# A change to a kernel

A Trainium2 kernel in raw Bass. Each change is traced through the code before it is run; then its result is given, and at the end why.

## The inputs

The reference program's inputs, by name, type and shape:

~~~text
x: float32 [64, 32, 512]
ctx_768: float32 [64, 257, 384]
L0_xattn_Wq: float32 [512, 1024]
L0_xattn_Wk: float32 [384, 1024]
L0_xattn_Wv: float32 [384, 1024]
L0_xattn_Wo: float32 [1024, 512]
L0_xattn_bo: float32 [512]
L0_attn_Wq: float32 [512, 1024]
L0_attn_Wk: float32 [512, 1024]
L0_attn_Wv: float32 [512, 1024]
L0_attn_Wo: float32 [1024, 512]
L0_attn_rel_bias_emb: float32 [32, 16]
L0_ffn_clip_x: float32 [1]
L0_ffn_clip_down: float32 [1]
L0_ffn_w_gate: float32 [1408, 512]
L0_ffn_w_up: float32 [1408, 512]
L0_ffn_w_down: float32 [512, 1408]
~~~

## The kernel

This version passes the check below. Parts that the changes do not touch are left out, as marked.

~~~python
from contextlib import ExitStack
import concourse.bass as bass
import numpy as np
from concourse import mybir
ALU = mybir.AluOpType
ACT = mybir.ActivationFunctionType
F32 = mybir.dt.float32
F32R = mybir.dt.float32r
BF16 = mybir.dt.bfloat16
I32 = mybir.dt.int32
AX_X = mybir.AxisListType.X
P = 128
EPS = 1e-5
RSQRT_SEED = 0x5F3759DF
ROUND = 1.5 * 2.0 ** 23
# ... lines 16 to 26 left out
def project_units():
    u = [(("XT", 0, i), ("s0", "s1", "t0", "t1")[i]) for i in range(4)]
    u += [(("WK", 0, c), ("q0", "q1", "o1")[c]) for c in range(3)]
    for s in range(4):
        u += [(("Q", s, j), ("o0", "o1")[j % 2]) for j in range(2)]
        u.append((("Q", s, 2), "o0"))
        if s == 0:
            u += [(("WK", 1, c), ("s0", "s1", "t0")[c]) for c in range(3)] + [(("RT",), "t1")]
        u.append((("Q", s, 3), "o1"))
        for gp in range(2):
            if gp:
                u += [(("Q", s, j), ("o0", "o1")[j % 2]) for j in range(4, 8)]
# ... lines 39 to 47 stand in the diff
            [(("PV", b, m), ("o0", "o1")[(b * 3 + m) % 2]) for m in range(3)])
def cross_units(section):
    u = []
    for b in range(4):
        u += [(("S", b, rg), ("s0", "s1", "q0", "q1")[rg]) for rg in range(4)]
        if b or section != "first":
# ... lines 54 to 118 left out
def gate_up_units(last=False):
# ... lines 120 to 133 left out
def build_kernel(nc, x, ctx_768, Wq, Wk, Wv, Wo, bo, a_Wq, a_Wk, a_Wv, a_Wo, rel_emb, clip_x, clip_down,
                 w_gate, w_up, w_down, out):
    NB, SQ, D = x.shape
    SK, DC = ctx_768.shape[1:]
    INNER = Wq.shape[1]
# ... lines 139 to 141 left out
    TILES = TOK // P
    KD, KC, KI = D // P, DC // P, INNER // P
    SKP = SK + 1
    QSCALE = 1.0 / 8.0
# ... lines 146 to 151 left out
    x_rows = x.rearrange("b s d -> (b s) d")
# ... lines 153 to 155 left out
    with ctx:
        def sem(name):
            return ctx.enter_context(nc.semaphore(name))
# ... lines 159 to 170 left out
        x_res = sb("x_res", [P, D], F32)
# ... lines 172 to 180 left out
        GROUP = 4
        GROUPS = TILES // GROUP
        WIDE = GROUP * P
        HB = 4 * KC * SQ
        raw = sb("raw", [P, 4, 4, HB], F32)
        wq_raw = nc.alloc_sbuf_tensor_at("wq_raw", [P, KD, INNER], F32, offset=PHASES)
        MIXED = sb.at
        qk = sb("qk", [P, 2, 4, KC, 4, P], F32R)
# ... lines 189 to 215 left out
        wo_raw = nc.alloc_sbuf_tensor_at("wo_raw", [P, KI, D], F32, offset=sb.at)
        wo_low = sb("wo_low", [P, KI, D], F32R)
        wo_high = sb("wo_high", [P, KI, D], F32R)
# ... lines 219 to 231 left out
        cT, c_nat, c_raw = [cT0, cT1], [c_nat0, c_nat1], [c_raw0, c_raw1]
# ... lines 233 to 301 left out
        s_wk = [sem(f"wk{r}_loaded") for r in range(2)]
        s_x0 = [sem(f"x_tile{i}_loaded") for i in range(3)]
        s_rem = sem("last_keys_loaded")
# ... lines 305 to 311 stand in the diff
        s_const = sem("constants_ready")
        s_id16 = sem("bf16_identity_ready")
        s_nat = sem("ctx_split_ready")
# ... lines 315 to 359 left out
        s_qhi = sem("qk_high_ready")
        s_qlo = sem("qk_low_ready")
        s_sub = sem("ctx_less_last_key")
        s_zero = sem("last_scores_zeroed")
# ... lines 364 to 372 left out
        s_wohi = sem("wo_high_ready")
        s_wolo = sem("wo_low_ready")
# ... lines 375 to 380 left out
        class Stage:
# ... lines 382 to 392 left out
            def before(self, b, t, section, n=0):
# ... lines 394 to 398 left out
        NONE = {b: 0 for b in BANKS}
        U1 = Stage(NONE, PLAN1)
        SPLIT1 = Stage(NONE, [(name, split_only(units), t0, turns) for name, units, t0, turns in PLAN1])
        CHUNKS = (3, 4, 4, 4)
# ... lines 403 to 416 left out
        def full(eng, place):
            b, n = place
            eng.wait_ge(filled[b], n + 1)
            return bank[b], drained[b]
# ... lines 421 to 424 left out
        def project(unit):
            return U1(unit, 0, "project")
# ... lines 427 to 445 left out
        def pe_first_q(pe):
            for i in range(GROUP):
                pe.wait_ge(copied[project(("XT", 0, i))[0]], SPLIT1(("XT", 0, i), 0, "project")[1] + 1)
# ... lines 449 to 459 left out
        def pe_group_qk(pe, s, j):
# ... lines 461 to 465 left out
            for c in range(KC):
                places = [empty(pe, project(("QK", s, j, c, par))) for par in range(2)]
                for part, moving in PARTS:
                    for par in range(2):
# ... lines 470 to 472 left out
                        if part == 1:
                            m.then_inc(places[par][1], 1)
# ... lines 475 to 488 left out
        def pe_project_all(pe):
# ... lines 490 to 492 left out
            for s in range(GROUPS):
# ... lines 494 to 501 left out
                    pe_group_q(pe, s, j)
                if s < GROUPS - 1:
# ... lines 504 to 513 stand in the diff
                m = pe.transpose(ps[:, k * P:(k + 1) * P], keys[:, k, c * P:(c + 1) * P], ident[:])
            m.then_inc(done, 1)
        def pe_ctxT(pe, t, b, section, chunks):
            if chunks[0] == 0:
                pe.wait_ge(s_sub, 4 * t + (b + 2))
            for c in chunks:
                pe_ctxT_chunk(pe, U1(("CT", b, c), t, section), c_raw[(b + 1) % 2], c)
        def wait_chunk(pe, t, b, section, c):
            if b:
                taken(pe, U1(("CT", b - 1, c), t, section))
            else:
                bk = ("t0", "t1")[c % 2]
                pe.wait_ge(drained[bk], U1.before(bk, t, section, 0 if c == 0 else 1))
        def pe_scores(pe, t, b, rg, section):
            if section == "first" and rg == 0 and b < 2:
                pe.wait_ge(s_zero, b + 1)
# ... lines 530 to 540 stand in the diff
            pe.wait_ge(s_scaled, 8 * t + 2 * b)
            pe.wait_ge(s_normed, 8 * t + 2 * b)
            for k in range(2):
                ps, done = empty(pe, U1(("PT", b, k), t, section))
                for rg in range(4):
                    m = pe.transpose(ps[:, rg * P:(rg + 1) * P], probs[(b - 1) % 2][:, rg, k * P:(k + 1) * P], ident[:])
                m.then_inc(done, 1)
        def pe_pv(pe, t, b, m, section):
            if m == 0:
                for k in range(2):
                    taken(pe, U1(("PT", b, k), t, section))
                pe.wait_ge(s_nat, 4 * t + b)
            ps, done = empty(pe, U1(("PV", b, m), t, section))
            for k in range(2):
                for part, moving in PARTS:
                    i = pe.matmul(ps[:], c_nat[(b - 1) % 2][:, part, k, m * P:(m + 1) * P], pT[:, moving, k, :],
                                  start=(k, part, moving) == (0, 0, 0), stop=(k, part) == (1, 1))
# ... lines 558 to 564 stand in the diff
            for h4 in range(4):
                for c in range(KC):
                    for par in range(2):
                        head, slot = 8 * n + 2 * h4 + par, (2 * n + par) * 4 + h4
                        i = pe.matmul(ps[64 * par:64 * par + 64, h4 * P:(h4 + 1) * P],
                                      wv[:, c, head * DH:(head + 1) * DH], oT[:, c, slot, :, :],
# ... lines 571 to 577 stand in the diff
            a, w = (aT_high, aT_low), (wo_high, wo_low)
            for k in range(KI):
                for part, moving in PARTS:
                    i = pe.matmul(ps[:], a[part][:, k, :], w[moving][:, k, :], start=(k, part, moving) == (0, 0, 0),
                                  stop=(k, part) == (KI - 1, 1))
            i.then_inc(done, 1)
        def pe_cross_tile(pe, t, section):
            begun, more = section != "first", section != "last"
            for b in range(4):
                before = begun or b > 0
                pe_scores(pe, t, b, 0, section)
                if before:
                    pe_probsT(pe, t, b, section)
# ... lines 591 to 609 stand in the diff
        def pe_cross_tail(pe):
            t, section = TILES, "tail"
            pe_probsT(pe, t, 0, section)
            pe_self_x(pe, 0, (0, 1))
            for m in range(KC):
# ... lines 615 to 620 left out
        def cols(n):
            return lambda ps: ps[:, 0:n]
        def act_high(act, place, out, in_):
            ps, _ = full(act, place)
            nc.scalar.activation(out, in_(ps), ACT.Copy).then_inc(copied[place[0]], 1)
# ... lines 626 to 633 left out
        def act_group_q(act, s, j):
            ps, _ = full(act, project(("Q", s, j)))
            nc.scalar.activation(flat(qT[:, 0, j, :, :]), ps[:], ACT.Copy,
                                 scale=QSCALE).then_inc(copied[project(("Q", s, j))[0]], 1)
        def act_group_qk(act, s, j):
            wait_slot(act, s, j)
            for c in range(KC):
                ps, free = full(act, project(("QK", s, j, c, 0)))
                nc.scalar.activation(staged[:, j % 4, :, 0, c * P:(c + 1) * P], tokens_of(ps), ACT.Copy).then_inc(free, 1)
        def act_wq_high(act, h):
            part = WQ_PARTS[h]
            act.wait_ge(s_wq[h], 16)
            nc.scalar.activation(wq[:, 0, :, part], wq_raw[:, :, part], ACT.Copy).then_inc(s_wqhi, 1)
        def act_start_weights(act, r):
# ... lines 648 to 650 left out
            if r:
                ps, free = full(act, project(("RT",)))
                nc.scalar.activation(flat(rem_all[:]), ps[:, 0:KC * NB], ACT.Copy).then_inc(free, 1)
        def act_qk_high(act, t, rg):
            act.wait_ge(s_qraw, 16 * t + 16)
            nc.scalar.activation(qk[:, 0, rg, :, :, :].rearrange("p c b (h q) -> p h (c b) q", h=4),
                                 raw[:, :, rg, :].rearrange("p h (a q) -> p h a q", q=SQ), ACT.Copy).then_inc(s_qhi, 1)
        def act_last_scalars(act, t, b, section):
            if section == "first" and b == 0:
                taken(act, project(("RT",)))
            elif b == 0:
                act.wait_ge(drained["o1"], U1.before("o1", t, section, 1))
            elif section != "first" or b > 1:
                taken(act, U1(("PV", b - 1, 2), t, section))
            batch = 4 * t
            later = rem_all[:, :, b:]
            one = later[:, :, batch:batch + 1] if isinstance(batch, int) else later[:, :, bass.ds(batch, 1)]
            nc.scalar.activation(c_last[:, b % 2, :].rearrange("p (c a) -> p c a", a=1), one, ACT.Copy).then_inc(s_last, 1)
        def act_project_all(act):
# ... lines 670 to 674 left out
            for s in range(GROUPS):
# ... lines 676 to 680 left out
                    act_group_qk(act, s, j)
                for j in range(4, 8):
                    act_group_q(act, s, j)
# ... lines 684 to 700 stand in the diff
            act_high(act, U1(("W", n), t, section), flat(aT_high[:, 4 * n:4 * n + 4, :]), cols(512))
        def act_cross_tile(act, t, section):
            begun, more = section != "first", section != "last"
            def exp(b, rg):
                bk, _ = U1(("S", b, rg), t, section)
                act.wait_ge(s_max, 16 * t + (4 * b + rg + 1))
                nc.scalar.activation(probs[b % 2][:, rg, 0:SK], bank[bk][:, 0:SK], ACT.Exp, bias=nmax[:, rg:rg + 1],
                                     accum_out=den[:, rg:rg + 1]).then_inc(drained[bk], 1)
            def scale(b, rg):
                act.wait_ge(s_rden, 16 * t + (4 * b + rg + 1))
                nc.scalar.activation(probs[b % 2][:, rg, 0:2 * P], probs[b % 2][:, rg, 0:2 * P], ACT.Copy,
# ... lines 712 to 723 stand in the diff
                scale(b, 0)
                if b == 1 and begun:
                    act_wv(act, t, 0, section)
                exp(b, 2)
                scale(b, 1)
# ... lines 729 to 734 stand in the diff
                    ctxT(b, 0)
                    ctxT(b, 1)
                act_last_scalars(act, t, b, section)
                if b == 3 and not more:
                    act_weight(act, "q")
                if b == 3 and more:
                    act_qk_high(act, t + 1, 2)
# ... lines 742 to 749 stand in the diff
                act_probsT(act, t, 0, k, section)
            act_self_x(act, 0)
            for n in range(2):
# ... lines 753 to 755 left out
        def dve_low(dve, place, split, out, high, in_):
            bk, _ = place
            dve.wait_ge(copied[bk], split[1] + 1)
            nc.vector.tensor_tensor(out, in_(bank[bk]), high.bitcast(F32), ALU.subtract).then_inc(drained[bk], 1)
        def project_low(dve, unit, out, high, in_):
            dve_low(dve, project(unit), SPLIT1(unit, 0, "project"), out, high, in_)
# ... lines 762 to 775 left out
        def dve_first_self_stats(dve, tiles):
            ch = Chain(dve, steps_before(GROUPS) + tiles.start, s_lnp)
            dve.wait_ge(s_xin, 16 * GROUPS + 16)
            for i in range(tiles.start, tiles.stop):
                ch.step(nc.vector.bn_stats(group_stats[:, i, :], x_in2[:, i, :]))
        def dve_first_self_spread(dve):
            ch = Chain(dve, steps_before(GROUPS) + GROUP, s_lnp)
            dve.wait_ge(s_lnp, steps_before(GROUPS) + GROUP)
            for i in range(GROUP):
                ch.step(nc.vector.bn_aggr(first_self[:, 2 * i:2 * i + 2], group_stats[:, i, :]))
        def pool_first_self_norm(pool):
# ... lines 787 to 789 left out
            pool.wait_ge(s_lnp, steps_before(GROUPS) + FIRST_SELF_STEPS)
# ... lines 791 to 828 left out
        def dve_group_norm(dve, s, x, out):
            for i in range(GROUP):
                nc.vector.tensor_scalar(out[:, i, :], x[:, i, :], group_ln[:, 0, i:i + 1], group_ln[:, 4, i:i + 1],
                                        ALU.subtract, ALU.mult).then_inc(s_xp, 1)
# ... lines 833 to 836 left out
        def dve_group_q(dve, s, j):
            bk, _ = project(("Q", s, j))
            dve.wait_ge(copied[bk], SPLIT1(("Q", s, j), 0, "project")[1] + 1)
            nc.vector.scalar_tensor_tensor(flat(qT[:, 1, j, :, :]), bank[bk][:], QSCALE, flat(qT[:, 0, j, :, :]).bitcast(F32),
                                           ALU.mult, ALU.subtract).then_inc(drained[bk], 1)
# ... lines 842 to 846 left out
        def dve_wq_low(dve, h):
            part = WQ_PARTS[h]
            dve.wait_ge(s_wqhi, h + 1)
            nc.vector.tensor_tensor(wq[:, 1, :, part], wq_raw[:, :, part], wq[:, 0, :, part].bitcast(F32),
                                    ALU.subtract).then_inc(s_wqlo, 1)
# ... lines 852 to 855 left out
        def dve_qk_low(dve, t, rg, section=None):
            if section:
                full(dve, U1(("S", 3, rg), t - 1, section))
            dve.wait_ge(s_qhi, 4 * t + (rg + 1))
            part = [qk[:, i, rg, :, :, :].rearrange("p c b (h q) -> p h (c b) q", h=4) for i in range(2)]
            nc.vector.tensor_tensor(part[1], raw[:, :, rg, :].rearrange("p h (a q) -> p h a q", q=SQ), part[0].bitcast(F32),
                                    ALU.subtract).then_inc(s_qlo, 1)
        def dve_project_all(dve):
# ... lines 864 to 872 left out
            for s in range(GROUPS):
# ... lines 874 to 883 left out
                for j in range(4, 8):
                    dve_group_q(dve, s, j)
                    if s < GROUPS - 1 and j == 4:
                        dve_group_rsqrt(dve, s + 1)
                    if s < GROUPS - 1 and j == 5:
                        for i in range(GROUP):
                            full(dve, project(("XT", s, i)))
                        dve_group_norm(dve, s + 1, x_in, x_nrm4)
# ... lines 892 to 910 stand in the diff
        def dve_probsT(dve, t, b, k, section):
            dve_cross_low(dve, ("PT", b, k), t, section, pT[:, 1, k, :], pT[:, 0, k, :], 512)
        def dve_wv(dve, t, n, section):
            part = slice(4 * n, 4 * n + 4)
            dve_cross_low(dve, ("W", n), t, section, flat(aT_low[:, part, :]), flat(aT_high[:, part, :]), 512)
        def dve_attended(dve, t, b, m, section):
            if m == 0:
                dve.wait_ge(s_last, 4 * t + b)
            ps, free = full(dve, U1(("PV", b, m), t, section))
            nc.vector.tensor_scalar(oT[:, m, :, (b - 1) % 4, :], ps[:].rearrange("p (s q) -> p s q", q=SQ),
                                    c_last[:, (b - 1) % 2, m:m + 1], None, ALU.add).then_inc(free, 1)
        def dve_x_out(dve, t, section):
# ... lines 923 to 925 left out
            nc.vector.tensor_tensor(x_out[:], ps[:], x_res[:], ALU.add).then_inc(free, 1)
        def dve_cross_tile(dve, t, section):
            begun, more = section != "first", section != "last"
            def row_max(b, rg):
                ps, _ = full(dve, U1(("S", b, rg), t, section))
                nc.vector.tensor_reduce(nmax[:, rg:rg + 1], ps[:, 0:SK], AX_X, ALU.max, negate=True).then_inc(s_max, 1)
            def inverse(b, rg):
                taken(dve, U1(("S", b, rg), t, section))
                nc.vector.reciprocal(rden[:, rg:rg + 1], den[:, rg:rg + 1]).then_inc(s_rden, 1)
            def norm(b, rg):
                dve.wait_ge(s_rden, 16 * t + (4 * b + rg + 1))
                nc.vector.tensor_scalar(probs[b % 2][:, rg, 0:2 * P], probs[b % 2][:, rg, 0:2 * P], rden[:, rg:rg + 1], None,
                                        ALU.mult).then_inc(s_normed, 1)
# ... lines 939 to 955 stand in the diff
                if b == 1 and begun:
                    dve_wv(dve, t, 0, section)
                row_max(b, 2)
                inverse(b, 1)
                if b == 1 and begun:
                    dve_wv(dve, t, 1, section)
                row_max(b, 3)
# ... lines 963 to 970 stand in the diff
                if after:
                    ctxT(b, 0)
# ... lines 973 to 980 stand in the diff
                if not more and b == 3:
                    dve_weight(dve, "q")
                if b == 3 and begun:
# ... lines 984 to 993 stand in the diff
                    dve_first_self_stats(dve, slice(2, 4))
        def dve_cross_tail(dve):
            t, section = TILES, "tail"
            for k in range(2):
                dve_probsT(dve, t, 0, k, section)
# ... lines 999 to 1006 left out
        def pool_less_last(pool, t, b):
            i = b % 2
            pool.wait_ge(s_ctx[i], 64 * t + 32 * (b // 2 + 1))
            row_ = last_row[i][:].rearrange("p (a d) -> p a d", a=1).to_broadcast([P, 2, DC])
            nc.gpsimd.tensor_tensor(c_raw[i][:], c_raw[i][:], row_, ALU.subtract).then_inc(s_sub, 1)
        def pool_split(pool, t, b, section):
            i = b % 2
# ... lines 1014 to 1022 stand in the diff
            G = nc.gpsimd
            G.tensor_tensor(flat(c_nat[i][:, 0, :, :]), flat(c_raw[i][:]), zero.to_broadcast([P, 2 * DC]),
                            ALU.add).then_inc(s_chi, 1)
            pool.wait_ge(s_chi, 4 * t + (b + 1))
# ... lines 1027 to 1042 stand in the diff
        def load_ctx(sp, batch, ahead):
            later = ctx_768[ahead:, :, :]
            keys = later[batch:batch + 1, :, :] if isinstance(batch, int) else later[bass.ds(batch, 1), :, :]
            sp.dma_start(c_raw[ahead % 2][:], keys[:, 0:2 * P, :].rearrange("a (k p) d -> p (a k) d", p=P)).then_inc(s_ctx[ahead % 2], 16)
            last = keys[:, 2 * P:SK, :].rearrange("a k d -> (a k) d").to_broadcast([P, DC])
            sp.dma_start(last_row[ahead % 2][:], last).then_inc(s_ctx[ahead % 2], 16)
        def load_x_group(sp, s):
            sp.dma_start(x_in[:], x_rows[s * WIDE:(s + 1) * WIDE, :].rearrange("(t p) d -> p t d", p=P)).then_inc(s_xin, 16)
        def load_qk(sp, t, ahead):
            later = qk_dram[ahead:]
            one = later[t:t + 1] if isinstance(t, int) else later[bass.ds(t, 1)]
            sp.dma_start(raw[:].rearrange("p h r n -> p (h r n)"), one.rearrange("a p h r n -> p (a h r n)")).then_inc(s_qraw, 16)
        def sp_project_all(sp):
            for i in range(GROUP):
                sp.dma_start(x_in[:, i, :], rows(x_rows, i)).then_inc(s_x0[i] if i < GROUP - 1 else s_xin, 16)
# ... lines 1058 to 1076 left out
            for s in range(GROUPS):
                if s == 2:
# ... lines 1079 to 1081 left out
                    load_qk(sp, 0, 0)
                for j in range(8):
                    for c in range(KC):
                        for par in range(2):
                            taken(sp, project(("QK", s, j, c, par)))
# ... lines 1087 to 1107 stand in the diff
                    sp.wait_ge(s_qlo, 4 * t + 4)
                    if more:
                        load_qk(sp, t, 1)
                    else:
                        sp.wait_ge(s_out, 16 * (GROUP + 1))
                        load_x1_group(sp, 0)
                        load_w2(sp, "q")
            if not more:
# ... lines 1116 to 1124 stand in the diff
                dst = x1_dram[(t - 1) * P:t * P, :]
            else:
                dst = x1_dram[bass.ds((t - 1) * P, P), :]
            sp.dma_start(dst, x_out[:]).then_inc(s_out, 16)
        def rows(ap, t, ahead=0):
            later = ap[ahead * P:, :]
            return later[t * P:(t + 1) * P, :] if isinstance(t, int) else later[bass.ds(t * P, P), :]
# ... lines 1132 to 1136 left out
        def pe_self_x(pe, s, tiles=range(GROUP)):
            for i in tiles:
                pe.wait_ge(s_xp, GROUP * (GROUPS + s) + i + 1)
# ... lines 1140 to 1161 left out
        def pe_self_scores(pe, s, j):
# ... lines 1163 to 1165 left out
            for i in range(GROUP):
                for par in range(2):
# ... lines 1168 to 1172 left out
                    if i == GROUP - 1:
                        m.then_inc(places[par][1], 1)
# ... lines 1175 to 1259 left out
        def act_copy(act, place, out):
            ps, free = full(act, place)
            nc.scalar.activation(out, ps[:], ACT.Copy).then_inc(free, 1)
# ... lines 1263 to 1279 left out
        def act_round_weights(act, c):
# ... lines 1281 to 1285 left out
            if c < FC:
                act.wait_ge(s_wclamp, 2 * c + 2)
                nc.scalar.activation(w_nat[:], w_stage[:], ACT.Copy, bias=-ROUND).then_inc(s_wround, 1)
            else:
                act.wait_ge(s_dclamp, c - FC + 1)
                nc.scalar.activation(wd_nat[:], wd_stage[:], ACT.Copy, bias=-ROUND).then_inc(s_wround, 1)
# ... lines 1292 to 1294 left out
        def act_weight(act, name):
            act.wait_ge(s_w2[name], 16)
            for raw_, high in zip(halves(w2_raw[name]), halves(w2_high[name])):
                nc.scalar.activation(high, raw_, ACT.Copy).then_inc(s_whigh, 1)
        def act_self_all(act):
            ps, free = full(act, own(("BIAS",)))
            nc.scalar.activation(bias[:].rearrange("p h k -> p k h"), ps[:].rearrange("p (k h) -> p k h", h=HEADS),
                                 ACT.Copy).then_inc(free, 1)
# ... lines 1303 to 1340 left out
        def dve_self_scores(dve, s, j):
            if (s, j) == (0, 0):
                taken(dve, own(("BIAS",)))
            for par in range(2):
                head = 2 * j + par
                ps, free = full(dve, own(("SC", s, j, par)))
                nc.vector.tensor_tensor(pr2[:, :, head, :], ps[:, 0:GROUP * SQ].rearrange("p (t k) -> p t k", k=SQ),
                                        bias[:, head:head + 1, :].to_broadcast([P, GROUP, SQ]), ALU.add).then_inc(free, 1)
        def dve_self_max(dve, s, i, ch):
# ... lines 1350 to 1354 left out
            V.tensor_tensor(pr2[:, i, :, :], pr2[:, i, :, :],
                            mx2[:, i, :].rearrange("p (h a) -> p h a", a=1).to_broadcast([P, HEADS, SQ]),
                            ALU.subtract).then_inc(s_shift, 1)
# ... lines 1358 to 1372 left out
        def dve_self_out(dve, s, i, ch2):
# ... lines 1374 to 1376 left out
            dve.wait_ge(s_xres, 16 * t + 16 * (TILES + 1))
# ... lines 1378 to 1399 left out
        def dve_out_norm(dve, s, tiles, ch2):
            V = nc.vector
            last = s == GROUPS - 1
# ... lines 1403 to 1450 left out
        def dve_weight(dve, name):
            for h in range(2):
                raw_, high, low = (halves(a)[h] for a in (w2_raw[name], w2_high[name], w2_low[name]))
                dve.wait_ge(s_whigh, 2 * "qkvo".index(name) + h + 1)
                nc.vector.tensor_tensor(low, raw_, high.bitcast(F32), ALU.subtract).then_inc(s_wlow, 1)
        def dve_self_all(dve):
            ch, ch2 = Chain(dve, 0, s_dve), Chain(dve, 0, s_ln2)
            for s in range(GROUPS):
                more = s < GROUPS - 1
# ... lines 1460 to 1513 left out
        def load_chunk(sp, c):
            if c >= FC:
                sp.dma_start(wd_stage[:], rows(w_down, c - FC)).then_inc(s_down_raw, 16)
                return
            for w, src in enumerate((w_gate, w_up)):
                sp.dma_start(w_stage[:, w, :], rows(src, c)).then_inc(s_raw, 16)
# ... lines 1520 to 1527 left out
        def sp_self_all(sp):
# ... lines 1529 to 1532 left out
            for s in range(GROUPS):
                more = s < GROUPS - 1
# ... lines 1535 to 1539 left out
                sp.dma_start(x_res2[:], rows(x1_dram, GROUP * s)).then_inc(s_xres, 16)
# ... lines 1541 to 1544 left out
                first = sum(CHUNKS[:s])
# ... lines 1546 to 1550 left out
                for i in range(GROUP):
                    t = GROUP * s + i
                    taken(sp, own(("WO2", s, i)))
                    sp.dma_start(rows(x1_dram, t), x_out4[:, i, :]).then_inc(s_out, 16)
                    if i < GROUP - 1:
                        sp.dma_start(x_res2[:], rows(x1_dram, t + 1)).then_inc(s_xres, 16)
                    if not more and i == 0:
# ... lines 1558 to 1560 left out
                        sp.wait_ge(s_x3st, 16 * (GROUPS - 1))
# ... lines 1562 to 1578 left out
        def pe_gate_up(pe, n, section):
            for b in ("q0", "q1"):
                pe.wait_ge(drained[b], U3.before(b, n, section, 1))
# ... lines 1582 to 1626 left out
        def act_x_scale(act, half, turn):
# ... lines 1628 to 1630 left out
            nc.scalar.activation(x_stage[:, tokens(half), :], later[:, bass.ds(4 * turn, 2), :], ACT.Copy,
                                 scale=tiny[:, 7:8], bias=ROUND).then_inc(s_xscaled, 1)
# ... lines 1633 to 1636 left out
        def act_x_take(act, half, n, section, turn):
# ... lines 1638 to 1642 left out
            nc.scalar.activation(dst, bf16_blocks(ps, 2 * D).rearrange("p (k t) n -> p k (t n)", t=2),
                                 ACT.Copy).then_inc(free, 1)
        def act_gate_up(act, n, section):
            for i in range(FC):
                empty(act, U3(("U", i), n, section))
                ps, free = full(act, U3(("G", i), n, section))
                nc.scalar.activation(silu[i % 4][:], ps[:], ACT.Silu, scale=gu_scale[:, i:i + 1]).then_inc(free, 1)
# ... lines 1650 to 1656 left out
        def act_ffn(act):
            act.wait_ge(s_clip, 32)
            nc.scalar.activation(tiny[:, 0:2], clips[:], ACT.Exp, scale=-1.0).then_inc(s_sig, 1)
            act.wait_ge(s_dclamp, KD)
            nc.scalar.activation(sd_wide[:], down_scale[:].rearrange("p (c a) -> p c a", a=1).to_broadcast([P, KD, P]),
                                 ACT.Copy).then_inc(s_wide, 1)
# ... lines 1663 to 1668 left out
            nc.scalar.activation(xq_nat[:, late, :], x_stage[:, late, :], ACT.Copy, bias=-ROUND).then_inc(s_x1, 1)
# ... lines 1670 to 1677 left out
            for n in range(NCH):
                for p, (i0, i1) in enumerate(PIECES):
                    if (n, p) != (0, 0):
                        data = h_all[:, n, i0:i1, :]
                        nc.scalar.activation(data, data, ACT.Copy, scale=tiny[:, 11:12], bias=ROUND).then_inc(s_hscaled, 1)
# ... lines 1683 to 1701 left out
        def dve_gate_up(dve, n, section):
# ... lines 1703 to 1705 left out
            def h_max(i, count=2):
                taken(dve, U3(("U", i), n, section))
                first = i + 1 - count
# ... lines 1709 to 1812 left out
        def sp_ffn(sp):
# ... lines 1814 to 1817 left out
            for k in range(NCH):
                for m in range(3 if k == NCH - 1 else 4):
                    sp.wait_ge(s_o, 4 * k + m + 1)
                    sp.dma_start(rows(out_rows, 4 * k + m), y_sb[k % 2][m][:]).then_inc(s_store[k % 2][m], 16)
            for half in range(2):
                part = slice(256 * half, 256 * half + 256)
                sp.wait_ge(s_o, TILES + half)
                sp.dma_start(rows(out_rows, TILES - 1)[:, part], y_sb[1][3][:, part]).then_inc(s_store[half][3], 16)
            for m in range(4):
                for k in range(2):
                    sp.wait_ge(s_store[k][m], 48 if (k, m) == (0, 3) else 32)
        block = ctx.enter_context(nc.Block())
# ... lines 1830 to 1836 stand in the diff
            sp.wait_ge(s_blocks, 1)
            for i in range(KPB):
                sp.dma_start(emb[BUCKETS * i:BUCKETS * (i + 1), HEADS * i:HEADS * (i + 1)], rel_emb).then_inc(s_emb, 16)
            sp_x1(sp, TILES, "tail")
            sp_self_all(sp)
            sp_ffn(sp)
        @block.gpsimd
        def _(pool):
            G = nc.gpsimd
# ... lines 1846 to 1852 stand in the diff
            full(pool, U1(("S", 3, 3), TILES - 1, "last"))
            G.memset(emb[:], 0.0).then_inc(s_blocks, 1)
# ... lines 1855 to 1862 left out
            pe_cross_tile(pe, 0, "first")
            with pe.Fori(1, TILES - 1) as t:
                pe_cross_tile(pe, t, "loop")
            pe_cross_tile(pe, TILES - 1, "last")
# ... lines 1867 to 1872 left out
            act_cross_tile(act, 0, "first")
            with act.Fori(1, TILES - 1) as t:
                act_cross_tile(act, t, "loop")
            act_cross_tile(act, TILES - 1, "last")
# ... lines 1877 to 1883 left out
            dve_cross_tile(dve, 0, "first")
            with dve.Fori(1, TILES - 1) as t:
                dve_cross_tile(dve, t, "loop")
            dve_cross_tile(dve, TILES - 1, "last")
# ... lines 1888 to 1893 left out
def kernel(**inputs):
# ... lines 1895 to 1900 left out
    for name in _INS:
        a = _np.ascontiguousarray(inputs[name])
        arrays[f"in_{name}_dram"] = a
        args.append(nc.dram_tensor(f"in_{name}_dram", a.shape, _mybir.dt.from_np(a.dtype), kind="ExternalInput").ap())
    shape = inputs['x'].shape
    args.append(nc.dram_tensor("out_0_dram", shape, _mybir.dt.float32, kind="ExternalOutput").ap())
# ... lines 1907 to 1909 left out
~~~

## The check

Each version is built for the chip and then run in the instruction-level simulator with its race detector on. The run must end, and the outputs must be finite and agree with the reference within bounds. A version can fail by a data race, a semaphore race, a deadlock, NaN or inf, wrong values, a read of memory that it has not written, or a refusal by the build. The simulator fills memory that was never written with NaN and refuses most reads of bytes that still belong to an earlier tile.

## Change 1, to the kernel above

~~~diff
--- before.py
+++ after.py
@@ -39,9 +39,12 @@
                 if s < 3:
                     u += [(("XT", s + 1, i), ("s0", "s1", "t0", "t1")[i]) for i in range(4)]
                 else:
-                    u += [(("CT", "start", c), ("t0", "t1")[c % 2]) for c in range(3)]
-            u += [(("QK", s, 4 * gp + h4, c, par), (("q0", "q1"), ("s0", "s1"), ("t0", "t1"))[c][par])
-                  for h4 in range(4) for c in range(3) for par in range(2)]
+                    u += [(("CT", "start", c), ("t0", "t1")[c]) for c in range(2)]
+            for h4 in range(4):
+                u += [(("QK", s, 4 * gp + h4, c, par), (("q0", "q1"), ("s0", "s1"), ("t0", "t1"))[c][par])
+                      for c in range(3) for par in range(2)]
+                if (s, gp, h4) == (3, 1, 0):
+                    u.append((("CT", "start", 2), "t0"))
     return u
 def previous_units(b):
     return ([(("PT", b, 0), "t0"), (("PT", b, 1), "t1")] +
@@ -305,7 +308,8 @@
         s_last = sem("last_key_scalars")
         WQ_PARTS = (slice(0, 256), slice(256, 512), slice(512, 1024))
         s_wq = [sem(f"wq{h}_loaded") for h in range(3)]
-        s_wvo = sem("wv_wo_bo_loaded")
+        s_wvo = sem("wv_bo_loaded")
+        s_wo = sem("wo_loaded")
         s_xres = sem("x_res_loaded")
         s_ctx = [sem(f"ctx{i}_loaded") for i in range(2)]
         s_out = sem("out_stored")
@@ -504,10 +508,12 @@
                     pe_group_x(pe, s + 1)
                 else:
                     pe.wait_ge(s_sub, 1)
-                    for c in range(KC):
+                    for c in range(2):
                         pe_ctxT_chunk(pe, project(("CT", "start", c)), c_raw[0], c)
                 for j in range(4, 8):
                     pe_group_qk(pe, s, j)
+                    if (s, j) == (GROUPS - 1, 4):
+                        pe_ctxT_chunk(pe, project(("CT", "start", 2)), c_raw[0], 2)
         def pe_ctxT_chunk(pe, place, keys, c):
             ps, done = empty(pe, place)
             for k in range(2):
@@ -530,11 +536,12 @@
             if b == 0:
                 pe.wait_ge(s_qlo, 4 * t + (rg + 1))
             ps, done = empty(pe, U1(("S", b, rg), t, section))
+            keys = SKP if section == "first" or (b, rg) == (0, 3) else 2 * P
             for c in range(KC):
                 if rg == 0:
                     wait_chunk(pe, t, b, section, c)
                 for part, moving in PARTS:
-                    m = pe.matmul(ps[:, 0:SKP], qk[:, part, rg, c, b, :], cT[b % 2][:, moving, c, :],
+                    m = pe.matmul(ps[:, 0:keys], qk[:, part, rg, c, b, :], cT[b % 2][:, moving, c, 0:keys],
                                   start=(c, part, moving) == (0, 0, 0), stop=(c, part) == (KC - 1, 1))
             m.then_inc(done, 1)
         def pe_probsT(pe, t, b, section):
@@ -558,7 +565,7 @@
             i.then_inc(done, 1)
         def pe_wv(pe, t, n, section):
             if n == 0:
-                pe.wait_ge(s_wvo, 48)
+                pe.wait_ge(s_wvo, 32)
                 for m in range(KC):
                     taken(pe, U1(("PV", 0, m), t, section))
             ps, done = empty(pe, U1(("W", n), t, section))
@@ -571,7 +578,7 @@
                                       start=c == 0, stop=c == KC - 1)
             i.then_inc(done, 1)
         def pe_wo(pe, t, section):
-            pe.wait_ge(s_wolo, 2)
+            pe.wait_ge(s_wolo, 4)
             for n in range(2):
                 taken(pe, U1(("W", n), t, section))
             ps, done = empty(pe, U1(("WO",), t, section))
@@ -591,19 +598,23 @@
                 pe_scores(pe, t, b, 1, section)
                 if b == 1 and begun:
                     pe_wv(pe, t, 0, section)
+                if not before:
+                    pe_ctxT(pe, t, b, section, (0, 1))
                 pe_scores(pe, t, b, 2, section)
                 if b == 1 and begun:
                     pe_wv(pe, t, 1, section)
+                if not before:
+                    pe_ctxT(pe, t, b, section, (2,))
                 pe_scores(pe, t, b, 3, section)
                 if before:
                     pe_pv(pe, t, b, 0, section)
-                if more or b < 3:
+                if before and (more or b < 3):
                     pe_ctxT(pe, t, b, section, (0, 1))
                 if before:
                     pe_pv(pe, t, b, 1, section)
                 if b == 3 and begun:
                     pe_wo(pe, t, section)
-                if more or b < 3:
+                if before and (more or b < 3):
                     pe_ctxT(pe, t, b, section, (2,))
                 if before:
                     pe_pv(pe, t, b, 2, section)
@@ -684,17 +695,23 @@
                 if s < GROUPS - 1:
                     act_group_x(act, s + 1)
                 else:
-                    for c in range(KC):
-                        act_high(act, project(("CT", "start", c)), cT[0][:, 0, c, 0:2 * P], cols(2 * P))
+                    for c in range(2):
+                        act_start_context(act, c)
                 for j in range(4, 8):
                     act_group_qk(act, s, j)
-                    if s == GROUPS - 1 and j >= 6:
-                        act_qk_high(act, 0, j - 6)
+                    if (s, j) == (GROUPS - 1, 4):
+                        act_start_context(act, 2)
+                    if s == GROUPS - 1 and j in (4, 6):
+                        act_qk_high(act, 0, j // 2 - 2)
             for rg in range(2, 4):
                 act_qk_high(act, 0, rg)
-        def act_wo_high(act, h):
-            act.wait_ge(s_wvo, 48)
-            nc.scalar.activation(wo_high[:, 4 * h:4 * h + 4, :], wo_raw[:, 4 * h:4 * h + 4, :], ACT.Copy).then_inc(s_wohi, 1)
+        def act_start_context(act, c):
+            act_high(act, project(("CT", "start", c)), cT[0][:, 0, c, 0:2 * P], cols(2 * P))
+        def wo_quarter(ap, k):
+            return ap[:, 2 * k:2 * k + 2, :]
+        def act_wo_high(act, k):
+            act.wait_ge(s_wo, 16)
+            nc.scalar.activation(wo_quarter(wo_high, k), wo_quarter(wo_raw, k), ACT.Copy).then_inc(s_wohi, 1)
         def act_probsT(act, t, b, k, section):
             act_high(act, U1(("PT", b, k), t, section), pT[:, 0, k, :], cols(512))
         def act_wv(act, t, n, section):
@@ -712,12 +729,22 @@
                                      scale=rden[:, rg:rg + 1]).then_inc(s_scaled, 1)
             def ctxT(b, c):
                 act_high(act, U1(("CT", b, c), t, section), cT[(b + 1) % 2][:, 0, c, 0:2 * P], cols(2 * P))
-            for b in range(4):
-                before, after = begun or b > 0, more or b < 3
+            if not begun:
+                exp(0, 0)
+                exp(0, 1)
+                ctxT(0, 0)
+                ctxT(0, 1)
+                scale(0, 0)
+                ctxT(0, 2)
+                exp(0, 2)
+                scale(0, 1)
+                exp(0, 3)
+                act_last_scalars(act, t, 0, section)
+            for b in range(0 if begun else 1, 4):
+                after = more or b < 3
                 exp(b, 0)
-                if before:
-                    for k in range(2):
-                        act_probsT(act, t, b, k, section)
+                for k in range(2):
+                    act_probsT(act, t, b, k, section)
                 if b == 3 and more:
                     act_qk_high(act, t + 1, 0)
                 exp(b, 1)
@@ -729,6 +756,8 @@
                 if b == 1 and begun:
                     act_wv(act, t, 1, section)
                 exp(b, 3)
+                if b == 2 and not begun:
+                    act_wo_high(act, 1)
                 if b == 3 and more:
                     act_qk_high(act, t + 1, 1)
                 if after:
@@ -742,8 +771,10 @@
                     act_qk_high(act, t + 1, 3)
                 if after:
                     ctxT(b, 2)
-                if section == "first" and b in (1, 2):
-                    act_wo_high(act, b - 1)
+                if b < 3 and not begun:
+                    act_wo_high(act, 2 * (b - 1))
+            if not begun:
+                act_wo_high(act, 3)
         def act_cross_tail(act):
             t, section = TILES, "tail"
             for k in range(2):
@@ -892,19 +923,18 @@
                 if s < GROUPS - 1:
                     dve_group_x(dve, s + 1)
                 else:
-                    for c in range(KC):
-                        project_low(dve, ("CT", "start", c), cT[0][:, 1, c, 0:2 * P], cT[0][:, 0, c, 0:2 * P], cols(2 * P))
+                    for c in range(2):
+                        dve_start_context(dve, c)
                     nc.vector.memset(cT[0][:, :, :, 2 * P:SKP].bitcast(F32), 0.0).then_inc(s_zero, 1)
                 for j in range(4, 8):
                     dve_group_qk(dve, s, j)
-                    if s == GROUPS - 1 and j >= 6:
-                        dve_qk_low(dve, 0, j - 6)
-            for rg in range(2, 4):
-                dve_qk_low(dve, 0, rg)
-        def dve_wo_low(dve, h):
-            dve.wait_ge(s_wohi, h + 1)
-            part = slice(4 * h, 4 * h + 4)
-            nc.vector.tensor_tensor(wo_low[:, part, :], wo_raw[:, part, :], wo_high[:, part, :].bitcast(F32),
+                    if (s, j) == (GROUPS - 1, 4):
+                        dve_start_context(dve, 2)
+        def dve_start_context(dve, c):
+            project_low(dve, ("CT", "start", c), cT[0][:, 1, c, 0:2 * P], cT[0][:, 0, c, 0:2 * P], cols(2 * P))
+        def dve_wo_low(dve, k):
+            dve.wait_ge(s_wohi, k + 1)
+            nc.vector.tensor_tensor(wo_quarter(wo_low, k), wo_quarter(wo_raw, k), wo_quarter(wo_high, k).bitcast(F32),
                                     ALU.subtract).then_inc(s_wolo, 1)
         def dve_cross_low(dve, unit, t, section, out, high, n):
             dve_low(dve, U1(unit, t, section), SPLIT1(unit, t, section), out, high, cols(n))
@@ -939,17 +969,31 @@
             def ctxT(b, c):
                 v = cT[(b + 1) % 2]
                 dve_cross_low(dve, ("CT", b, c), t, section, v[:, 1, c, 0:2 * P], v[:, 0, c, 0:2 * P], 2 * P)
-            for b in range(4):
-                before, after = begun or b > 0, more or b < 3
+            if not begun:
+                dve.wait_ge(s_qlo, 2)
+                dve_qk_low(dve, 0, 2)
+                row_max(0, 0)
+                nc.vector.memset(cT[1][:, :, :, 2 * P:SKP].bitcast(F32), 0.0).then_inc(s_zero, 1)
+                dve_qk_low(dve, 0, 3)
+                row_max(0, 1)
+                inverse(0, 0)
+                ctxT(0, 0)
+                ctxT(0, 1)
+                inverse(0, 1)
+                row_max(0, 2)
+                ctxT(0, 2)
+                inverse(0, 2)
+                norm(0, 2)
+                row_max(0, 3)
+                inverse(0, 3)
+                norm(0, 3)
+            for b in range(0 if begun else 1, 4):
+                after = more or b < 3
                 qk_next = b == 3 and more
                 row_max(b, 0)
-                if section == "first" and b == 0:
-                    nc.vector.memset(cT[1][:, :, :, 2 * P:SKP].bitcast(F32), 0.0).then_inc(s_zero, 1)
-                if before:
-                    dve_probsT(dve, t, b, 0, section)
+                dve_probsT(dve, t, b, 0, section)
                 row_max(b, 1)
-                if before:
-                    dve_probsT(dve, t, b, 1, section)
+                dve_probsT(dve, t, b, 1, section)
                 inverse(b, 0)
                 if b == 3 and not more:
                     dve_first_self_spread(dve)
@@ -963,8 +1007,7 @@
                 inverse(b, 2)
                 if qk_next:
                     dve_qk_low(dve, t + 1, 0, section)
-                if before:
-                    dve_attended(dve, t, b, 0, section)
+                dve_attended(dve, t, b, 0, section)
                 inverse(b, 3)
                 if qk_next:
                     dve_qk_low(dve, t + 1, 1, section)
@@ -973,8 +1016,7 @@
                     ctxT(b, 1)
                 norm(b, 2)
                 norm(b, 3)
-                if before:
-                    dve_attended(dve, t, b, 1, section)
+                dve_attended(dve, t, b, 1, section)
                 if qk_next:
                     dve_qk_low(dve, t + 1, 2, section)
                     dve_qk_low(dve, t + 1, 3, section)
@@ -984,10 +1026,13 @@
                     dve_x_out(dve, t, section)
                 if after:
                     ctxT(b, 2)
-                if before:
-                    dve_attended(dve, t, b, 2, section)
-                if section == "first" and b >= 2:
-                    dve_wo_low(dve, b - 2)
+                dve_attended(dve, t, b, 2, section)
+                if b < 3 and not begun:
+                    dve_wo_low(dve, 2 * (b - 1))
+                    if b == 2:
+                        dve_wo_low(dve, 1)
+            if not begun:
+                dve_wo_low(dve, 3)
                 if not more and b == 1:
                     dve_first_self_stats(dve, slice(0, 2))
                 if not more and b == 2:
@@ -1014,9 +1059,9 @@
             if b > 1 or (b == 1 and section != "first"):
                 full(pool, U1(("PV", b - 1, 2), t, section))
             elif b == 1:
-                full(pool, U1(("CT", 0, 2), t, section))
+                full(pool, project(("QK", GROUPS - 1, 7, KC - 1, 1)))
             elif section == "first":
-                full(pool, project(("CT", "start", 2)))
+                full(pool, project(("XT", GROUPS - 1, GROUP - 1)))
             else:
                 pool.wait_ge(filled["o1"], U1.before("o1", t, section))
             pool.wait_ge(s_sub, 4 * t + (b + 1))
@@ -1027,16 +1072,32 @@
             G.tensor_tensor(c_nat[i][:, 1, :, :], c_raw[i][:], c_nat[i][:, 0, :, :].bitcast(F32),
                             ALU.subtract).then_inc(s_nat, 1)
         def pool_bias(pool, t):
+            pool.wait_ge(s_wvo, 32)
             pool.wait_ge(s_xres, 16 * t)
             nc.gpsimd.tensor_tensor(x_res[:], x_res[:], bo_all[:], ALU.add).then_inc(s_xb, 1)
+        def pool_qk_low(pool, t, rg):
+            pool.wait_ge(s_qhi, 4 * t + (rg + 1))
+            part = [qk[:, i, rg, :, :, :].rearrange("p c b (h q) -> p h (c b) q", h=4) for i in range(2)]
+            nc.gpsimd.tensor_tensor(part[1], raw[:, :, rg, :].rearrange("p h (a q) -> p h a q", q=SQ),
+                                    part[0].bitcast(F32), ALU.subtract).then_inc(s_qlo, 1)
+        def pool_first_tile(pool):
+            pool_less_last(pool, 0, 0)
+            pool_less_last(pool, 0, 1)
+            pool_split(pool, 0, 0, "first")
+            for rg in range(2):
+                pool_qk_low(pool, 0, rg)
+            pool.wait_ge(s_qlo, 4)
+            pool_split(pool, 0, 1, "first")
+            for b in range(2, 4):
+                pool_less_last(pool, 0, b)
+                pool_split(pool, 0, b, "first")
+            pool_less_last(pool, 0, 4)
         def pool_cross_tile(pool, t, section):
-            if section == "first":
-                pool_less_last(pool, t, 0)
             for b in range(4):
                 pool_split(pool, t, b, section)
                 if section != "last" or b < 3:
                     pool_less_last(pool, t, b + 1)
-                if b == 1 and section != "first":
+                if b == 1:
                     pool_bias(pool, t)
             if section == "last":
                 pool_first_self_norm(pool)
@@ -1087,21 +1148,30 @@
                     pair = qk_dram[GROUP * s:GROUP * (s + 1), :, j % 4, 2 * (j // 4):2 * (j // 4) + 2, :]
                     sp.dma_start(pair.rearrange("t p r n -> p t (r n)"),
                                  staged[:, j % 4, :, :, :].rearrange("p t r n -> p t (r n)")).then_inc(s_staged[j % 4], 16)
+                    if (s, j) == (GROUPS - 1, 4):
+                        full(sp, project(("CT", "start", 2)))
+                        sp.wait_ge(s_nat, 1)
+                        load_ctx(sp, 0, 2)
                     if j == 3 and s < GROUPS - 2:
                         sp.wait_ge(s_xp, GROUP * (s + 2))
                         load_x_group(sp, s + 2)
-            sp.wait_ge(s_nat, 1)
-            load_ctx(sp, 0, 2)
             for i in range(4):
                 sp.wait_ge(s_staged[i], 32 * GROUPS)
+            sp.dma_start(wo_raw[:], Wo.rearrange("(k p) n -> p k n", p=P)).then_inc(s_wo, 16)
+            full(sp, U1(("CT", 0, 2), 0, "first"))
+            sp.wait_ge(s_nat, 2)
+            load_ctx(sp, 0, 3)
+            load_qk(sp, 0, 1)
             sp.dma_start(wv[:], Wv.rearrange("(k p) n -> p k n", p=P)).then_inc(s_wvo, 16)
-            sp.dma_start(wo_raw[:], Wo.rearrange("(k p) n -> p k n", p=P)).then_inc(s_wvo, 16)
             sp.dma_start(bo_all[:], bo.rearrange("(a n) -> a n", a=1).to_broadcast([P, D])).then_inc(s_wvo, 16)
             sp.dma_start(x_res[:], rows(x_rows, 0)).then_inc(s_xres, 16)
+            for b in range(2, 4):
+                sp.wait_ge(s_nat, b + 1)
+                load_ctx(sp, 0, b + 2)
         def sp_cross_tile(sp, t, section):
-            begun, more = section != "first", section != "last"
+            more = section != "last"
             for b in range(4):
-                if (more or b < 2) and (begun or b):
+                if more or b < 2:
                     sp.wait_ge(s_nat, 4 * t + (b + 1))
                     load_ctx(sp, 4 * t, b + 2)
                 if b == 0:
@@ -1116,9 +1186,8 @@
                 taken(sp, U1(("S", 3, 3), t, section))
                 load_w2(sp, "k")
                 sp.dma_start(chosen[:], hot_dram).then_inc(s_emb, 16)
-            if begun:
-                sp_x1(sp, t, section)
-                sp.dma_start(x_res[:], rows(x_rows, t)).then_inc(s_xres, 16)
+            sp_x1(sp, t, section)
+            sp.dma_start(x_res[:], rows(x_rows, t)).then_inc(s_xres, 16)
         def sp_x1(sp, t, section):
             taken(sp, U1(("WO",), t, section))
             if isinstance(t, int):
@@ -1830,7 +1899,6 @@
         @block.sync
         def _(sp):
             sp_project_all(sp)
-            sp_cross_tile(sp, 0, "first")
             with sp.Fori(1, TILES - 1) as t:
                 sp_cross_tile(sp, t, "loop")
             sp_cross_tile(sp, TILES - 1, "last")
@@ -1846,7 +1914,7 @@
             G.memset(zero, 0.0).then_inc(s_const, 1)
             G.memset(minus_half, -0.5).then_inc(s_const, 1)
             pool.wait_ge(s_const, 2)
-            pool_cross_tile(pool, 0, "first")
+            pool_first_tile(pool)
             with pool.Fori(1, TILES - 1) as t:
                 pool_cross_tile(pool, t, "loop")
             pool_cross_tile(pool, TILES - 1, "last")
~~~

### Trace

1. Hunks in order.
 - `project_units`: `CT start` 0 and 1 keep their place on t0 and t1. `CT start 2` moves behind the QK units of j = 4 in group 3, on t0.
 - Semaphores: `s_wvo` loses the Wo load, and `s_wo` is new.
 - `pe_project_all`: chunk 2 is transposed after `pe_group_qk(3, 4)`.
 - `pe_scores`: columns shrink to 256, except in "first" and at (0,3).
 - `pe_wv` waits for 32, `pe_wo` waits for `s_wolo` 4.
 - `pe_cross_tile`: the first batch's ctxT moves between scores.
 - ACT: qk_high at j 4 and 6, Wo in quarters, batch 0 of the first tile written out.
 - DVE: qk_low of rg 0 and 1 removed, Wo in quarters, batch 0 written out, the loop tail re-indented around the Wo calls.
 - Pool: new split waits, `pool_qk_low`, `pool_first_tile`, `pool_bias` waits on `s_wvo`.
 - SP: loads of the first tile inlined, `sp_cross_tile(0, "first")` removed.

2. Start context. The plan and the PE agree: QK(3,4,...) and then `CT start 2`. ACT calls `act_start_context(act, 2)` after `act_group_qk` at j = 4, and DVE does likewise. Chunk 0 on t0 is drained by DVE before the QK units with c = 2 take t0, so each engine meets the turns in the same order. `c_raw[0]` is reloaded only after `full(sp, project(("CT", "start", 2)))` and `s_nat` 1, which covers both its readers.

3. `s_qlo`. Pool increments for rg 0 and 1, behind `s_qhi` 1 and 2. ACT gives `j // 2 - 2` = 0 and 1, then rg 2 and 3. DVE's `dve.wait_ge(s_qlo, 2)` stands before its own increments 3 and 4, so PE's waits for rg+1 each have one meaning. Pool's operands `raw` and `qk` are SBUF, legal for that engine.

4. Could the first batch lock?
 - PE needs `s_zero` 1 and `s_qlo` 1 for S(0,0). DVE first needs `s_qlo` 2 from Pool, which needs the context loads, XT(3,3), `s_sub` and `s_qhi`.
 - PE's ctxT(0,1) waits for `s_sub` 2. Pool raises it at the second `pool_less_last`, before any wait on DVE.
 - ACT runs exp 0, exp 1, CT 0, CT 1, scale 0, CT 2, exp 2, scale 1, exp 3. DVE gives max 0, max 1, inverse 0, CT 0, CT 1, inverse 1, max 2, CT 2, inverse 2, norm 2, max 3, inverse 3, norm 3.
 - Exp(0,2) needs max 3, which stands after inverse 1, and that needs only exp(0,1). ACT's CT 2 needs the PE only, and the PE issues it after S(0,2). Exp(0,3) needs max 4, after norm(0,2), which needs `s_rden` 3. The order has no cycle.

5. `load_qk(sp, 0, 1)` lost its printed wait `s_qlo >= 4`. SP waits for `s_nat` 2, and Pool reaches that only after `pool.wait_ge(s_qlo, 4)`. All reads of `raw` for tile 0 are then done, ACT's included, since each low part waits for its high part.

6. Context loads 2 to 5.
 - Load 3 overwrites `c_raw[1]`; SP holds `full(CT(0,2))` and `s_nat` 2.
 - Load 4 overwrites `c_raw[0]` at `s_nat` 3. Pool's split(2) waited for PV(1,2), which PE issues after ctxT(1,2); matmuls complete in program order, by the Trainium skill's TensorE page.
 - Load 5 does the same with `s_nat` 4 and PV(2,2).

7. Wo quarters. ACT's order is 0 (b = 1), 1 (b = 2, after exp 3), 2 (end of b = 2), 3 (after the loop). DVE takes 0, then 2 with `s_wohi` 3, then 1, then 3 with 4. Four `s_wolo` increments meet PE's wait for 4. `s_wo` gets 16 from one DMA. `s_wvo` gets 32 from wv and bo, and its waits want the full 32.

8. Narrow scores. `row_max` still reads column 256 (`0:SK`). The first tile writes it as zero in all four banks, and a matmul with `start` clears bits, not data, as the Trainium skill's PSUM page states. Later tiles rewrite it at (0,3) on q1. Which banks W and WO take stands on lines left out, so no fault can be shown.

9. The DVE loop tail. After the change it reads, with its indentation:
 `if b < 3 and not begun:` at loop-body depth, then, one level out, `if not begun:` with body `dve_wo_low(dve, 3)`. The unchanged context lines follow at that same body depth: `if not more and b == 1: dve_first_self_stats(dve, slice(0, 2))` and `if not more and b == 2: ... slice(2, 4)`. Do they still belong to the loop? They do not: `if not begun:` at 12 columns ended the `for b`, and the lines at 16 columns are now its body. It is valid Python, so nothing is refused on that account.

10. By section.
 - "first": `begun` is False, so the block is entered once with b = 3 and `more` True. Both stats tests fail.
 - "loop": `begun` is True, block skipped.
 - "last": `begun` is True, block skipped, although this is the only cross-tile section with `not more`. Hence `dve_first_self_stats` is never issued. Before the change it ran in "last" at b = 1 and b = 2, four `bn_stats` steps in all.

11. The consequence. In "last" at b = 3 DVE calls `dve_first_self_spread(dve)`, kept after `inverse(b, 0)`. It executes `dve.wait_ge(s_lnp, steps_before(GROUPS) + GROUP)`. The projection norms account for `steps_before(GROUPS)`; the `GROUP` = 4 further ones were the steps of `dve_first_self_stats`, whose Chain starts at `steps_before(GROUPS) + tiles.start` on `s_lnp`. Could another engine supply them? `pool_first_self_norm` waits on `s_lnp` for `FIRST_SELF_STEPS` beyond the same base, so it is a consumer. DVE itself stands at the wait and cannot pass to any later step.

12. What stops with it: DVE never gives inverse(3,1), row_max(3,2) or row_max(3,3) of the last tile. ACT waits on `s_max`, PE on a bank that ACT does not drain, SP on `taken(S(3,3))`. No one can move.

13. Forecast. The hang is certain on every schedule once the last tile is reached. The work ahead of it (steps 2 to 8) shows no race or refusal in the printed lines; overlays and the W banks remain unseen. The most likely first failure is a deadlock at DVE's `s_lnp` wait in the last tile's batch 3.

Verdict before the run: it deadlocks (chance of passing: 2 in 100).

### Result

The version deadlocked.

~~~text
DeadlockException: Deadlock detected!
simulate(): machine quiescent with 67 timeline(s) still parked — deadlock:
  core 0 I-11186: parked on SemWait { wait: SyncWait { sync_type: semaphore, id: 192, ant_name: Some("group_norm_step"), wait_mode: sem_ge_imm, wait_value: Some(92), wait_reg: None }, receive_overhead_ns: 7 }
  core 0 I-3598: parked on SemWait { wait: SyncWait { sync_type: semaphore, id: 123, ant_name: Some("drained_q1"), wait_mode: sem_ge_imm, wait_value: Some(112), wait_reg: None }, receive_overhead_ns: 29 }
[cut]
~~~

## Trying a fix

Steps 9 to 11 found this fault. `group_norm_step` is `s_lnp`, and 92 matches DVE's wait for `steps_before(GROUPS) + GROUP`; the four missing increments belong to the captured stats calls. The `drained_q1` wait for 112 is likely the PE's, held up by DVE.

~~~diff
--- before.py
+++ after.py
@@ -1032,10 +1032,10 @@
                     if b == 2:
                         dve_wo_low(dve, 1)
-            if not begun:
-                dve_wo_low(dve, 3)
                 if not more and b == 1:
                     dve_first_self_stats(dve, slice(0, 2))
                 if not more and b == 2:
                     dve_first_self_stats(dve, slice(2, 4))
+            if not begun:
+                dve_wo_low(dve, 3)
         def dve_cross_tail(dve):
             t, section = TILES, "tail"
~~~

The two stats calls run again inside the batch loop of "last", at b = 1 and b = 2, so their four steps stand before the spread's wait at b = 3. The last Wo quarter keeps its place after the loop of "first", so `s_wolo` still reaches 4. No wait or operand changes. What remains is a fault behind the deadlock, in the tail or the self-attention part, which the change barely touches. Chance of passing: 90 in 100.

The patched version passed the check.

The pass confirms that the missing stats steps were the fault, and it closes the forecast's doubt about a second one behind the deadlock, in the simulator; the patched version was not run on a chip. The patch cures the fault and gives up nothing of the change: the last Wo quarter stays after the loop. A test for `b == 3` inside the loop would serve as well. The printed lines do not bear out the engine given for `drained_q1`: the message names none, and SP's `taken(sp, U1(("S", 3, 3), t, section))` in the last tile, which step 12 lists, fits it too, since S(3,3) stands on q1 and its exp needs the `row_max(3, 3)` that DVE never gives. The count of 112 rests on left-out lines. In either case that wait follows from DVE's.

## Why change 1 failed

The rule, from the code, is that a wait needs an increment some instruction issues. Before the change the two stats calls stood in the body of `for b in range(4):`, where "last" reached them at b = 1 and b = 2, ahead of the spread at b = 3. A chip would hang too (not run): the Trainium skill's page on debugging hangs names unsatisfiable semaphore waits as a cause.

The trace in hindsight. The forecast was right. Steps 9 to 11 decided it: the dedent, the section table, and the wait for `GROUP` further steps. Step 11 took the base count `steps_before(GROUPS)` and the link of the Chain's steps to `s_lnp` partly from left-out lines; step 8 said that the W and WO banks were unseen. The pass of the patched version settles, for the simulator, the doubts on the first batch's order, the narrow scores and the reload of `raw`, since those lines stand unchanged in it. It says nothing on them for a chip.

To carry over. When a change adds a block at a shallower indentation just before unchanged lines of a loop, re-read which block those lines now belong to, and check in each section that every increment a later wait counts is still issued.
